# A change to a kernel

A Trainium2 kernel in raw Bass. Each change is traced through the code before it is run; then its result is given, and at the end why.

## The inputs

From the reference program:

~~~python
kernel_name = 'mk_adaln_d1_jaxref_r4_1663d6'
~~~

The reference program's inputs, by name, type and shape:

~~~text
L0_attn_hidden_states: float32 [2, 2048, 512]
L0_attn_in_proj_w: float32 [2048, 512]
L0_attn_conv_w: float32 [1024, 1, 4]
L0_attn_conv_b: float32 [1024]
L0_attn_x_proj_w: float32 [160, 1024]
L0_attn_dt_proj_w: float32 [1024, 128]
L0_attn_dt_proj_b: float32 [1024]
L0_attn_A_log: float32 [1024, 16]
L0_attn_D: float32 [1024]
L0_attn_out_proj_w: float32 [512, 1024]
L0_ffn_factors: float32 [8, 512, 512]
L0_ffn_bias: float32 [512]
L0_c: float32 [2, 512]
L0_wmod: float32 [512, 3072]
~~~

## The kernel

This version passes the check below. Parts that the changes do not touch are left out, as marked.

~~~python
from contextlib import ExitStack
import itertools
import math
import concourse.bass as bass
from concourse import mybir
F32 = mybir.dt.float32
ALU = mybir.AluOpType
ACT = mybir.ActivationFunctionType
P = 128
BATCH, SEQ, DIM = 2, 2048, 512
E, N, TAPS, RANK_DT = 1024, 16, 4, 128
RANK = 8
EPS = 1e-5
ROWS = 256
LB = ROWS // P
CHUNKS = BATCH * SEQ // ROWS
KD = DIM // P
KE = E // P
PAIRS = KE // 2
UNITS = N * PAIRS
STEPS = UNITS // 2
BANKS = 3
QUAD = 4
QUADS = UNITS // QUAD
UB_RING = 3
D_RING = 4
DVE_TAPS = 1
PE_TAPS = range(DVE_TAPS, TAPS - 1)
H_RING = 3
H_LATE = 3
M_AT = (2, 2)
IN_AT = ((2, 3, 4, 5, 7, 8, 9, 10), (1, 3, 4, 5, 8, 9, 10, 11))
# ... lines 33 to 43 stand in the diff
POOLED = FIRST_POOL + FOLD_POOL + EVERY_POOL * (CHUNKS - 2)
FINAL = CHUNKS - 1
CONV_B, DT_B, SKIP, A_AT = TAPS, TAPS + 1, TAPS + 2, TAPS + 3
CHAN = A_AT + N
SA, CA, SB, CB = range(4)
STAGED = [0, 1, 3, 4, 2, 5]
# ... lines 50 to 52 left out
NORMS = 2 + LB
# ... lines 54 to 56 left out
def wait(eng, sem, value):
    if value > 0:
        eng.wait_ge(sem, value)
# ... lines 60 to 62 left out
    return DVE_TAPS if c else TAPS - 1
def tap_start(c, q):
    return 2 * (PAIRS * c + q) * DVE_TAPS + 2 * (TAPS - 1 - DVE_TAPS) * (PAIRS if c else q)
def quad_of(unit):
    return unit // QUAD, unit % QUAD
def closes_pair(quad):
# ... lines 69 to 81 stand in the diff
def count(flags):
# ... lines 83 to 90 stand in the diff
    c, g = quad // QUADS, quad % QUADS
# ... lines 92 to 97 stand in the diff
    banks = []
    for unit in ALL_UNITS:
        banks.append(unit if unit < BANKS else banks[FREED[unit - BANKS]])
    return banks
def slot_table():
    slots, slot = [], 0
    for k in POOLED:
        if slot + k > P_RING:
# ... lines 106 to 109 left out
FIRST_SLOT = slot_table()
def slots_of(quad):
    return range(FIRST_SLOT[quad], FIRST_SLOT[quad] + POOLED[quad])
def turned_before(quad):
    before = quad - 1
    while before >= 0 and set(slots_of(quad)).isdisjoint(slots_of(before)):
        before -= 1
    return before + 1
def build(nc, x, win_m, xp_t, dt_t, wo_t, chan, cond_t, wmod, factors, bias, out):
    x_rows = x.rearrange("b (n t p) d -> b n p t d", t=LB, p=P)
    out_rows = out.rearrange("b (n t p) d -> b n p t d", t=LB, p=P)
# ... lines 121 to 124 left out
    bank_of, freed_as = bank_table(), FREED
    ffn_dram = nc.dram_tensor("ffn_scratch", (HALVES, P, 2 * DIM), F32).ap()
    wo_dram = nc.dram_tensor("wo_scratch", (PAIRS, P, 2 * DIM), F32).ap()
    bc_dram = nc.dram_tensor("bc_scratch", (2, 2, N * ROWS), F32).ap()
    with ExitStack() as ctx:
        def sb(name, shape):
            return ctx.enter_context(nc.sbuf_tensor(name, shape, F32))
        def bank(name):
            return ctx.enter_context(nc.psum_tensor(name, [P, 512], F32))
        def sem(name):
            return ctx.enter_context(nc.semaphore(name))
# ... lines 136 to 141 left out
        ident = sb("ident", [P, P])
# ... lines 143 to 150 left out
        small = sb("small", [P, 3, LB])
        bias_in = sb("bias_in", [P, KD])
        bias_col = sb("bias_col", [P, KD, BATCH])
        xa = sb("xa", [P, LB, DIM])
# ... lines 155 to 162 left out
        bc_s = tanh_s[0:2 * N, ROWS:2 * ROWS]
        stat_a = sb("stat_a", [P, LB, 6])
        mv_a = sb("mv_a", [P, LB, 2])
        nrm_a = sb("nrm_a", [P, 2, LB])
        dt = sb("dt", [P, DT_PAIRS, 2, ROWS])
        u = sb("u", [P, U_PAIRS, 2, ROWS])
        b_all = sb("b_all", [P, N, ROWS])
        c_all = sb("c_all", [P, N, ROWS])
# ... lines 171 to 176 stand in the diff
        column = sb("column", [P, N, KE])
        y_rows = sb("y_rows", [P, LB, E])
        xc = sb("xc", [P, LB, DIM])
        yg = sb("yg", [P, KE, ROWS])
        z2 = pre_z[:, 0:LB * DIM].rearrange("p (t d) -> p t d", t=LB)
        stat_c = sb("stat_c", [P, LB, 6])
        mv_c = sb("mv_c", [P, LB, 2])
        nrm_c = sb("nrm_c", [P, 2, LB])
# ... lines 185 to 191 left out
        cond_all = xc[:, :, :].rearrange("p t d -> p (t d)").rearrange("p (k b q) -> p k b q", k=KD, b=BATCH)
        decay = [bank(f"decay{i}") for i in range(BANKS)]
        y_bank = bank("y_bank")
        bank_a = [bank(f"bank_a{i}") for i in range(2)]
        bank_c = [bank(f"bank_c{i}") for i in range(2)]
        ub_made, decay_made, scanned = sem("ub_made"), sem("decay_made"), sem("scanned")
# ... lines 198 to 203 stand in the diff
        a_free = [sem(f"a_free{i}") for i in range(2)]
        c_full = [sem(f"c_full{i}") for i in range(2)]
        c_free = [sem(f"c_free{i}") for i in range(2)]
        xa_loaded, bn_a, stats_a, norm_a, z_a = sem("xa_loaded"), sem("bn_a"), sem("stats_a"), sem("norm_a"), sem("z_a")
        pre_made, tap_done, tapped, diag_made, tanh_h_made, skip_made = sem("pre_made"), sem("tap_done"), sem("tapped"), sem("diag_made"), sem("tanh_h_made"), sem("skip_made")
        pair_read = sem("pair_read")
        dt_made, u_made = sem("dt_made"), sem("u_made")
        h_loaded = [sem(f"h_loaded{i}") for i in range(H_TILES)]
        z_loaded = [sem(f"z_loaded{i}") for i in range(Z_TILES)]
        h_used, z_used = sem("h_used"), sem("z_used")
        bc_stored, h_copied = sem("bc_stored"), sem("h_copied")
        b_loaded = [sem(f"b_loaded{i}") for i in range(2)]
        c_loaded = [sem(f"c_loaded{i}") for i in range(2)]
        fac_added = sem("fac_added")
        ffn_loaded, bias_loaded, ffn_stored = sem("ffn_loaded"), sem("bias_loaded"), sem("ffn_stored")
        wo_scaled, ffn_scaled = sem("wo_scaled"), sem("ffn_scaled")
        wo_kept, wo_stored, ffn_kept, gate_turned = sem("wo_kept"), sem("wo_stored"), sem("ffn_kept"), sem("gate_turned")
        xc_loaded, bn_c, stats_c, norm_c, z_c = sem("xc_loaded"), sem("bn_c"), sem("stats_c"), sem("norm_c"), sem("z_c")
        tanh_g_made, out_stored = sem("tanh_g_made"), sem("out_stored")
        small_loaded, xp_loaded, wo_loaded = sem("small_loaded"), sem("xp_loaded"), sem("wo_loaded")
        stage_loaded = [sem(f"stage_loaded{i}") for i in range(2)]
        stage_used = [sem(f"stage_used{i}") for i in range(2)]
        consts_made, rate_exp, cond_tanh, prep = sem("consts_made"), sem("rate_exp"), sem("cond_tanh"), sem("prep")
        bias_scaled, mods_copied, mods_turned = sem("bias_scaled"), sem("mods_copied"), sem("mods_turned")
        b_spread, b_first, c_first = sem("b_spread"), sem("b_first"), sem("c_first")
        u_first, ub_first = sem("u_first"), sem("ub_first")
        sums_out, norm_l, shift_l, z_l, h2_made = sem("sums_out"), sem("norm_l"), sem("shift_l"), sem("z_l"), sem("h2_made")
        mods_made, rows_abs, rows_sign, rows_made, ident_set = sem("mods_made"), sem("rows_abs"), sem("rows_sign"), sem("rows_made"), sem("ident_set")
        a_jobs, a_frees, c_jobs = A_JOBS[0] * CHUNKS, A_FREES * CHUNKS, C_JOBS * (CHUNKS - 1)
        block = ctx.enter_context(nc.Block())
        def h_lane(c, q):
            return bank_c[q % 2] if c == 0 and q >= 2 else bank_a[q % 2]
        def rows_of(view, c):
            return view[c // PER, c % PER]
        def wait_u(eng, pairs):
            if pairs == 1:
                eng.wait_ge(u_first, 1)
            else:
                wait(eng, u_made, pairs - 1)
# ... lines 243 to 246 left out
        def _(sp):
# ... lines 248 to 251 left out
            def store_bc(c, par):
                sp.wait_ge(a_free[1], A_FREES * c + 4)
                sp.dma_start(bc_dram[par].rearrange("i (n r) -> (i n) r", n=N), bc_s[:, :]).then_inc(bc_stored, 16)
            def load_b(c, par, h):
                if c:
                    sp.wait_ge(ub_made, QUADS * c - 2 * (1 - h) - 1)
                    wait(sp, column_made, SEAM_COLUMNS * seam_count(c - 1))
                sp.wait_ge(bc_stored, 16 * c + 16)
                n0 = h * N // 2
                src = bc_dram[par, 0:1, n0 * ROWS:(n0 + N // 2) * ROWS].to_broadcast([P, N * ROWS // 2])
                sp.dma_start(b_all[:, n0:n0 + N // 2, :].rearrange("p n r -> p (n r)"), src).then_inc(b_loaded[h], 16)
            def load_c(c, par, h):
                if c:
                    sp.wait_ge(multiplied, products_after(UNITS * c - (1 if h else N // 2 + 1)))
                    sp.wait_ge(pooled, QUADS * c - 2 * (1 - h))
                sp.wait_ge(bc_stored, 16 * c + 16)
                n0 = h * N // 2
                src = bc_dram[par, 1:2, n0 * ROWS:(n0 + N // 2) * ROWS].to_broadcast([P, N * ROWS // 2])
                sp.dma_start(c_all[:, n0:n0 + N // 2, :].rearrange("p n r -> p (n r)"), src).then_inc(c_loaded[h], 16)
# ... lines 271 to 310 left out
            def load_quad(dst, i, at, loaded):
                src = bc_dram[0, i:i + 1, at * QUAD * ROWS:(at + 1) * QUAD * ROWS].to_broadcast([P, QUAD * ROWS])
                sp.dma_start(dst[:, at * QUAD:(at + 1) * QUAD, :].rearrange("p n r -> p (n r)"), src).then_inc(loaded, 16)
# ... lines 314 to 332 left out
            def load_xc(c):
# ... lines 334 to 336 left out
                wait(sp, out_stored, 16 * c)
# ... lines 338 to 400 left out
            for t in range(LB):
                sp.wait_ge(c_free[t], c_jobs + 2)
                sp.dma_start(rows_of(out_rows, FINAL)[:, t, :], xc[:, t, :]).then_inc(out_stored, 16)
# ... lines 404 to 406 left out
        def _(pool):
            pool.memset(ident[:, :], 1.0).then_inc(ident_set, 1)
# ... lines 409 to 418 left out
            def deviations(c, mv, nrm, done, normed, used):
                pool.wait_ge(done, c + 1)
                wait(pool, used, c)
# ... lines 422 to 428 left out
            def make_u(c, q):
                pair, k = PAIRS * c + q, slice(2 * q, 2 * q + 2)
                pool.wait_ge(dt_made, pair + 1)
                pool.tensor_tensor(u[:, pair % U_PAIRS, :, :], dt[:, pair % DT_PAIRS, :, :], hc[:, k, :], ALU.mult).then_inc(u_made, 1)
            def carry_seam(c, half):
                es = slice(KE // 2 * half, KE // 2 * (half + 1))
                pool.wait_ge(seam_decay, 2 * seam_count(c) - 1 + half)
                pool.wait_ge(carried, carries_after(UNITS * (c - 1) + N * es.stop // 2 - 1))
# ... lines 437 to 444 left out
            def make_ub(quad):
# ... lines 446 to 453 left out
                wait(pool, scanned, QUAD * (quad - UB_RING + 1))
# ... lines 455 to 458 left out
            def multiply_c(quad):
# ... lines 460 to 466 left out
                pool.wait_ge(scanned, last + 1)
                pool.wait_ge(carried, carries_after(last))
# ... lines 469 to 472 left out
            def add_factor(r):
                pool.wait_ge(ffn_loaded, 16)
                wait(pool, fac_added, 16 * (r - 1))
                pool.dma_start(ffn[:, :, :], fac_v[r], accum_op=ALU.add).then_inc(fac_added, 16)
            def keep_wo(i):
# ... lines 478 to 480 left out
                wait(pool, wo_stored, 16 * i)
# ... lines 482 to 487 left out
            def keep_ffn(i):
# ... lines 489 to 492 left out
                wait(pool, ffn_stored, 16 * i)
# ... lines 494 to 509 left out
            def one_round(c, par, la, lc):
                for g in range(QUADS):
# ... lines 512 to 543 left out
                    if la is not None and g == 12:
                        make_u(c + 1, 0)
                    if la is not None and (c + 1) % PER and g == 13:
# ... lines 547 to 550 left out
            for t in range(LB):
                pool.wait_ge(stats_c, FINAL + 1 + t)
                if t == 0:
                    pool.wait_ge(z_c, FINAL)
# ... lines 555 to 558 left out
        def _(act):
            def keep_carry(unit):
                quad, i = quad_of(unit)
                pair, n = parts(unit)
                q, k = pair % PAIRS, POOLED[quad]
                if on_dve(unit):
# ... lines 565 to 570 stand in the diff
                        return
# ... lines 572 to 577 stand in the diff
                if n == 0:
                    act.wait_ge(marked, pair + 1)
                if unit >= BANKS:
                    before = freed_as[unit - BANKS]
# ... lines 582 to 587 stand in the diff
                                          dt[:, pair % DT_PAIRS, j, :], ACT.Exp, scale=decay_rate[:, e, n:n + 1])
                last.then_inc(decay_made, 1)
            def mark_starts(pair):
                wait_u(act, pair + 1)
                act.activation(dt[:, pair % DT_PAIRS, :, 0], small[:, 2, :], ACT.Copy).then_inc(marked, 1)
            def normalize(c, nrm, src, dst, chain, done):
                act.wait_ge(chain, NORMS * c + NORMS)
                for t in range(LB):
                    last = act.activation(dst[:, t, :], src[:, t, :], ACT.Identity,
                                          bias=nrm[:, 1, t:t + 1], scale=nrm[:, 0, t:t + 1])
                last.then_inc(done, 1)
            def modulate(src, dst, j, b, shift, scale):
                for i in range(2):
                    k = 2 * j + i
                    last = act.activation(dst[:, k, :], src[:, i * ROWS:(i + 1) * ROWS], ACT.Identity,
                                          bias=mods[:, shift, k, b:b + 1], scale=mods[:, scale, k, b:b + 1])
# ... lines 604 to 606 left out
            def modulate_before(c, j):
# ... lines 608 to 611 left out
                modulate(bank_a[j], hT[c % H_RING], j, c // PER, SA, CA).then_inc(a_free[j], 1)
            def copy_h(c, q):
                i, bk = q % 2, h_lane(c, q)
                h = bk[:, :].rearrange("p (j r) -> p j r", j=2)
                pair = slice(2 * q, 2 * q + 2)
# ... lines 617 to 622 left out
                elif c:
                    act.wait_ge(tapped, PAIRS * (c - 1) + q - 1)
                step = 3 * (PAIRS * c + q)
                act.activation(pre[i][:, :, 0:TAPS - 1], hist[c // PER][:, pair, :], ACT.Copy).then_inc(h_copied, 1)
                act.activation(pre[i][:, :, TAPS - 1:], h, ACT.Copy).then_inc(h_copied, 1)
                act.wait_ge(h_copied, step + 1)
                act.activation(hist[c // PER][:, pair, :], h[:, :, ROWS - TAPS + 1:], ACT.Copy).then_inc(h_copied, 1)
                act.wait_ge(h_copied, step + 3)
                for j in range(2):
                    e = 2 * q + j
                    last = act.activation(h[:, j, :], h[:, j, :], ACT.Identity,
                                          bias=conv[:, e, TAPS:TAPS + 1], scale=conv[:, e, TAPS - 1:TAPS])
# ... lines 635 to 645 left out
            def skip(c, q):
                pair = PAIRS * c + q
                act.wait_ge(a_free[q % 2], A_FREES * c + 2 + q // 2)
                wait(act, skip_turned, pair - 1)
                for j in range(2):
                    e = 2 * q + j
                    last = act.activation(skipped[:, q % 2, j, :], hc[:, e, :], ACT.Identity, scale=ch[:, e, SKIP:SKIP + 1])
                last.then_inc(skip_made, 1)
            def copy_y(pair):
# ... lines 655 to 660 stand in the diff
                    act.wait_ge(c_full[q % 2], C_JOBS * (c - 1) + 3 + q // 2)
                elif q == 2:
                    act.wait_ge(wo_scaled, PAIRS)
                act.activation(y_rows[:, :, 2 * q * P:2 * (q + 1) * P], y_bank[:, :].rearrange("p (t e) -> p t e", t=LB),
                               ACT.Copy).then_inc(y_copied, 1)
            def copy_dt(c):
                act.wait_ge(a_full[0], A_JOBS[0] * c + 4)
                act.activation(dtr[:, :], bank_a[0][:, 0:ROWS], ACT.Copy).then_inc(a_free[0], 1)
            def copy_bc(c):
                act.wait_ge(a_full[1], A_JOBS[1] * c + 4)
                wait(act, bc_stored, 16 * c)
                act.activation(bc_s[:, :], bank_a[1][0:2 * N, 0:ROWS], ACT.Copy).then_inc(a_free[1], 1)
            def soft_dt(c, q):
                pair = PAIRS * c + q
                act.wait_ge(a_full[q % 2], A_JOBS[q % 2] * c + 5 + q // 2)
                wait_u(act, pair - DT_PAIRS + 1)
                wait(act, decay_made, N * (pair - DT_PAIRS + 1))
                for j in range(2):
                    e, src = 2 * q + j, bank_a[q % 2][:, j * ROWS:(j + 1) * ROWS]
                    last = act.activation(dt[:, pair % DT_PAIRS, j, :], src, ACT.Softplus, bias=ch[:, e, DT_B:DT_B + 1])
                last.then_inc(dt_made, 1)
            def add_seam(quad):
                c, g = quad // QUADS, quad % QUADS
# ... lines 684 to 686 left out
                act.activation(ub[:, quad % UB_RING, :, :, 0], carry[:, n:n + QUAD, 2 * q:2 * q + 2], ACT.Copy).then_inc(ub_seamed, 1)
            def make_column(c, q, ns=slice(0, N)):
                pair = PAIRS * c + q
                act.wait_ge(u_made, pair)
                if q == 0:
                    act.wait_ge(b_loaded[2 * ns.start // N], 16 * c + 16)
                wait(act, seam_added, SEAM_ADDS * (seam_count(c) - 1))
                for j in range(2):
                    last = act.activation(column[:, ns, 2 * q + j], b_all[:, ns, 0], ACT.Identity,
                                          scale=u[:, pair % U_PAIRS, j, 0:1])
                last.then_inc(column_made, 1)
            def seam_decays(c, half):
                act.wait_ge(dt_made, PAIRS * c + 2 * half + 2)
                wait(act, seam_made, 2 * seam_count(c - 1) - 1 + half if seam_count(c - 1) else 0)
# ... lines 701 to 704 left out
            def tanh_gate(c, q):
# ... lines 706 to 712 left out
                act.activation(tanh_s[:, :], bank_c[q % 2][:, :], ACT.Tanh, scale=0.5).then_inc(tanh_g_made, 1)
            def tanh_gate_last(q):
                act.wait_ge(a_full[q % 2], a_jobs + q // 2 + 1)
                if q == 0:
                    act.wait_ge(bc_stored, 16 * CHUNKS)
                    act.wait_ge(a_full[1], a_jobs)
                    act.wait_ge(c_free[1], C_JOBS * (FINAL - 1) + 2)
                else:
                    act.wait_ge(a_free[(q - 1) % 2], a_frees + (q - 1) // 2 + 1)
                act.activation(tanh_s[:, :], bank_a[q % 2][:, :], ACT.Tanh, scale=0.5).then_inc(tanh_g_made, 1)
# ... lines 723 to 733 left out
            def rows_absolute(i, factor):
                for b in range(BATCH):
                    act.wait_ge(rows_sign, BATCH * i + b + 1)
                    act.activation(bank_c[b][:, :], bank_c[b][:, :], ACT.Abs, scale=2.0 * factor).then_inc(rows_abs, 1)
            act.wait_ge(small_loaded, 32)
            act.activation(decay_rate[:, :, :], ch[:, :, A_AT:], ACT.Exp).then_inc(rate_exp, 1)
            act.activation(cond_s[:, :, :], cond[:, :, :], ACT.Tanh, scale=0.5).then_inc(cond_tanh, 1)
# ... lines 741 to 757 left out
            def one_round(c, par, la, lc):
                for s in range(STEPS):
                    a = s - H_LATE if c == 0 else s
                    step = STEPS * c + s
                    pair = 2 * step // N
# ... lines 763 to 795 left out
                    if lc is not None and s in (1, 3, 5):
# ... lines 797 to 799 left out
                    if la is not None:
# ... lines 801 to 814 left out
                        if s == 28 and (c + 1) % PER:
                            make_column(c + 1, 0, slice(0, N // 2))
                    if c + 2 < CHUNKS and s == 30:
                        z_before(c + 2)
                    if lc is not None:
                        if s == 22:
                            z_after(c - 1)
# ... lines 822 to 827 stand in the diff
                        tanh_gate_last({20: 0, 21: 1, 23: 2, 25: 3}[s])
            rounds(one_round)
            for i in range(UNITS * CHUNKS - BANKS, UNITS * CHUNKS):
                keep_carry(freed_as[i])
            copy_y(PAIRS * CHUNKS - 1)
            for t in range(LB):
                act.wait_ge(shift_l, t + 1)
                act.activation(z2[:, t, :], xc[:, t, :], ACT.Identity,
                               bias=nrm_c[:, 1, t:t + 1], scale=nrm_c[:, 0, t:t + 1]).then_inc(z_l, 1)
            for t in range(LB):
                act.wait_ge(a_full[t], a_jobs + 5)
                for k in range(KD):
                    made = act.activation(hT[(FINAL + 1) % H_RING][:, k, t * P:(t + 1) * P], bank_a[t][:, k * P:(k + 1) * P], ACT.Identity,
                                          bias=mods[:, SB, k, BATCH - 1:BATCH],
                                          scale=mods[:, CB, k, BATCH - 1:BATCH])
                made.then_inc(h2_made, 1)
        @block.tensor
        def _(pe):
            def turn_skip(pair):
                pe.wait_ge(skip_made, pair + 1)
                wait(pe, y_copied, pair)
                for j in range(2):
                    for t in range(LB):
                        at = (2 * t + j) * P
                        last = pe.matmul(y_bank[:, at:at + P], skipped[:, pair % 2, j, t * P:(t + 1) * P], ident[:, :],
                                         start=(j == 0 and t == 0), stop=False, is_transpose=True, skip_group_check=True)
                last.then_inc(skip_turned, 1)
            def turn_state(tile, last_of_pair):
                for j in range(2):
                    for t in range(LB):
                        at = (2 * t + j) * P
                        last = pe.matmul(y_bank[:, at:at + P], tile[:, j, t * P:(t + 1) * P], ident[:, :],
                                         start=False, stop=last_of_pair, is_transpose=True, skip_group_check=True)
                return last
            def turn_on_dve(unit):
                if on_dve(unit):
# ... lines 864 to 869 stand in the diff
                for i in range(k):
                    last = turn_state(state_p[:, slot + i, :, :], False)
                last.then_inc(turned_p, 1)
            def turn_closing(step):
                quad = step // 2
                if step % 2 == 0 and quad >= 2 and not closes_pair(quad - 2):
                    turn_on_pool(quad - 2)
                if step % 2 == 0 and quad and closes_pair(quad - 1):
                    turn_on_pool(quad - 1)
                    turn_on_dve(2 * step - 1)
            def turn_states(step):
                quad = step // 2
                first = quad % (N // QUAD) == 0
                if step % 2 and first:
                    turn_skip(quad // (N // QUAD))
                    turn_on_dve(2 * step - 2)
# ... lines 886 to 896 stand in the diff
                        last = pe.transpose(bank_a[j][:, i * ROWS + t * P:i * ROWS + (t + 1) * P],
                                            xa[:, t, k * P:(k + 1) * P], ident[:, :])
                last.then_inc(a_full[j], 1)
            def project_in(dst, tile, hTc, j):
                for k in range(KD):
                    last = pe.matmul(dst[:, j * ROWS:(j + 1) * ROWS], tile[:, k, :], hTc[:, k, :],
                                     start=(k == 0), stop=(k == KD - 1))
                return last
            def add_tap(c, q):
# ... lines 906 to 908 left out
                for j in range(2):
                    for i, k in enumerate(PE_TAPS):
                        last = pe.matmul(h_lane(c, q)[:, j * ROWS:(j + 1) * ROWS], tap_diag[:, i, 2 * q + j, :],
                                         pre[q % 2][:, j, k:k + ROWS], start=False, stop=(k == TAPS - 2),
                                         skip_group_check=True)
                last.then_inc(tapped, 1)
            def project_h(c, q, j):
                if j == 0 and c == 0 and q >= 2:
                    pe.wait_ge(mods_made, 2)
                elif j == 0:
# ... lines 919 to 923 left out
                for k in range(KD):
                    last = pe.matmul(h_lane(c, q)[:, j * ROWS:(j + 1) * ROWS], win_h[i % H_TILES][:, k, :], hT[c % H_RING][:, k, :],
                                     start=(k == 0 and j == 0), stop=(k == KD - 1), skip_group_check=True)
# ... lines 927 to 947 left out
            def expand_dt(c, q):
                pe.wait_ge(a_free[q % 2], A_FREES * c + 4)
                if q >= 2:
                    pe.wait_ge(dt_made, PAIRS * c + q - 1)
# ... lines 952 to 956 left out
            def project_gate(c, q, j):
                if j == 0:
                    wait(pe, c_free[q % 2], C_JOBS * c + q // 2)
# ... lines 960 to 987 left out
            def turn_z(c, j):
                pe.wait_ge(z_c, c + 1)
                pe.wait_ge(c_free[j], C_JOBS * c + 5)
                for i in range(2):
                    for t in range(LB):
                        k = 2 * j + i
                        last = pe.transpose(bank_c[j][:, i * ROWS + t * P:i * ROWS + (t + 1) * P],
                                            z2[:, t, k * P:(k + 1) * P], ident[:, :])
                last.then_inc(c_full[j], 1)
            def spread_bias(t, b):
                for k in range(KD):
                    pe.matmul(bank_c[t][:, k * P:(k + 1) * P], bias_col[:, k, b:b + 1].to_broadcast([P, P]), ident[:, :],
                              start=(k == 0), stop=False, is_transpose=True, skip_group_check=True)
            def turn_gate():
                pe.wait_ge(rows_made, 2 * BATCH)
                for k in range(KD):
                    for b in range(BATCH):
                        at = k * BATCH + b
                        last = pe.matmul(bank_c[0][:, at:at + 1], gb[0:BATCH, b, k * P:(k + 1) * P], ident[0:BATCH, 0:1],
# ... lines 1007 to 1016 left out
            def project_ffn(c, t, ks):
                for k in ks:
                    last = pe.matmul(bank_c[t][:, :], hT[c % H_RING][:, k, t * P:(t + 1) * P], ffn[:, k, :],
                                     start=False, stop=(k == KD - 1), skip_group_check=True)
                if k == KD - 1:
                    last.then_inc(c_full[t], 1)
            def project_gate_last(q, j):
# ... lines 1024 to 1029 stand in the diff
                pe.wait_ge(z_loaded[i % Z_TILES], 16 * (i // Z_TILES + 1))
                made = project_in(bank_a[q % 2], win_z[i % Z_TILES], hT[FINAL % H_RING], j)
                made.then_inc(a_full[q % 2] if j else z_used, 1)
            def turn_sums_last(q):
                pe.wait_ge(y_copied, PAIRS * FINAL + q + 1)
                pe.wait_ge(a_free[q % 2], a_frees + 2 + q // 2)
                for j in range(2):
                    for t in range(LB):
                        m = 2 * q + j
                        made = pe.transpose(bank_a[q % 2][:, j * ROWS + t * P:j * ROWS + (t + 1) * P],
                                            y_rows[:, t, m * P:(m + 1) * P], ident[:, :])
# ... lines 1041 to 1049 left out
            def turn_z_last(t):
                pe.wait_ge(z_l, t + 1)
                pe.wait_ge(a_free[t], a_frees + 4)
                for k in range(KD):
                    made = pe.transpose(bank_a[t][:, k * P:(k + 1) * P], z2[:, t, k * P:(k + 1) * P], ident[:, :])
                made.then_inc(a_full[t], 1)
            def spread_b(i):
                if i == 0:
                    pe.wait_ge(a_free[1], 4)
                for j in range(2):
                    n = 2 * i + j
                    last = pe.matmul(bank_c[i][:, j * ROWS:(j + 1) * ROWS], ident[0:2 * N, n:n + 1].to_broadcast([2 * N, P]),
# ... lines 1062 to 1117 left out
            def one_round(c, par, la, lc):
                for s in range(STEPS):
# ... lines 1120 to 1173 left out
                    if lc is not None:
# ... lines 1175 to 1178 left out
                    if lc is not None:
                        for q, at in enumerate((9, 10, 11, 12)):
                            if s == at:
                                project_out(c - 1, 0, q)
                        for q, at in enumerate((13, 15, 15, 15)):
                            if s == at:
# ... lines 1185 to 1188 left out
                        if s == 23:
                            ffn_bias(c - 1, 0)
                            project_ffn(c - 1, 0, (0,))
                        if s == 23:
                            project_ffn(c - 1, 0, (1, 2, 3))
                        if s == 26:
# ... lines 1195 to 1200 stand in the diff
                    if la is not None:
                        if 28 <= s <= 31:
                            project_gate(c, (s - 28) // 2, s % 2)
                    else:
                        if s in (17, 18, 20, 22):
                            q = {17: 0, 18: 1, 20: 2, 22: 3}[s]
# ... lines 1207 to 1218 left out
            turn_on_pool(QUADS * CHUNKS - 2)
            turn_on_pool(QUADS * CHUNKS - 1)
            turn_on_dve(UNITS * CHUNKS - 1)
# ... lines 1222 to 1226 left out
            for t in range(LB):
# ... lines 1228 to 1230 left out
            for t in range(LB):
                pe.wait_ge(h2_made, t + 1)
                for k in range(KD):
                    made = pe.matmul(bank_c[t][:, :], hT[(FINAL + 1) % H_RING][:, k, t * P:(t + 1) * P], ffn[:, k, :],
                                     start=False, stop=(k == KD - 1), skip_group_check=True)
                made.then_inc(c_full[t], 1)
        @block.vector
        def _(dve):
            def scan(unit):
                quad, i = quad_of(unit)
                bk = decay[bank_of[unit]]
                dve.wait_ge(decay_made, unit + 1)
                if unit < QUAD:
                    dve.wait_ge(ub_first, unit + 1)
                elif i == 0 and quad // QUADS % PER:
                    dve.wait_ge(ub_seamed, seamed_count(quad))
                elif i == 0:
# ... lines 1248 to 1253 stand in the diff
                    dst = state_p[:, FIRST_SLOT[quad] + i - on_pool(quad)[0], :, :].rearrange("p j r -> p (j r)")
                dve.tensor_tensor_scan(dst, bk[:, :],
                                       ub[:, quad % UB_RING, i, :, :].rearrange("p j r -> p (j r)"),
                                       0.0, ALU.mult, ALU.add).then_inc(scanned, 1)
            def multiply_c(unit):
                if not on_dve(unit):
                    return
                n, i, bk = unit % N, products_after(unit) - 1, decay[bank_of[unit]]
                if unit < QUAD:
                    dve.wait_ge(c_first, 16)
                elif unit % UNITS < N:
                    dve.wait_ge(c_loaded[2 * n // N], 16 * (unit // UNITS) + 16)
                wait(dve, turned_d, i - D_RING + 1)
                dve.wait_ge(scanned, unit + 1)
                dve.tensor_tensor(sc_d[:, i % D_RING, :, :], bk[:, :].rearrange("p (j r) -> p j r", j=2),
                                  c_all[:, n:n + 1, :].to_broadcast([P, 2, ROWS]), ALU.mult).then_inc(multiplied, 1)
            def stats(c, src, stat, bn, used):
                wait(dve, used, c)
                for t in range(LB):
                    last = dve.bn_stats(stat[:, t, :], src[:, t, :])
                last.then_inc(bn, 1)
            def means(c, stat, mv, bn, done, normed):
                dve.wait_ge(bn, c + 1)
                wait(dve, normed, NORMS * c)
                for t in range(LB):
                    last = dve.bn_aggr(mv[:, t, :], stat[:, t, :])
                last.then_inc(done, 1)
            def shifts(c, mv, nrm, normed):
                dve.wait_ge(normed, NORMS * c + 2)
                for t in range(LB):
# ... lines 1284 to 1288 left out
            def taps(c, q):
                bk = h_lane(c, q)
# ... lines 1291 to 1298 left out
            def silu_before(c, q):
                dve.wait_ge(tanh_h_made, PAIRS * c + q + 1)
                wait(dve, skip_made, PAIRS * (c - 1) + q + 1)
# ... lines 1302 to 1312 left out
            def silu_gate_last(q):
                if q == 0:
                    dve.wait_ge(c_full[1], C_JOBS * (FINAL - 1) + 5)
                dve.wait_ge(tanh_g_made, PAIRS * FINAL + q + 1)
# ... lines 1317 to 1319 left out
            def gate_sums_last(q):
                dve.wait_ge(a_full[q % 2], a_jobs + 3 + q // 2)
                part = yg[:, 2 * q:2 * q + 2, :].rearrange("p k r -> p (k r)")
                dve.tensor_tensor(part, bank_a[q % 2][:, :], part, ALU.mult).then_inc(a_free[q % 2], 1)
# ... lines 1324 to 1345 left out
            def copy_mods(i, kind):
                dve.wait_ge(mods_turned, i + 1)
                dst = mods[:, kind, :, :].rearrange("p k b -> p (k b)")
                one = 1.0 if kind in (CA, CB) else 0.0
                dve.tensor_scalar(dst, bank_c[i % 2][:, 0:KD * BATCH], one, None, ALU.add).then_inc(mods_made, 1)
# ... lines 1351 to 1362 left out
            def make_first_u():
                dve.wait_ge(dt_made, 1)
# ... lines 1365 to 1460 left out
            for t in range(LB):
# ... lines 1462 to 1466 left out
                if t == 0:
                    dve.wait_ge(stats_c, FINAL)
                dve.bn_stats(stat_c[:, t, :], xc[:, t, :]).then_inc(bn_c, 1)
                dve.wait_ge(bn_c, FINAL + 1 + t)
                if t == 0:
                    dve.wait_ge(norm_c, NORMS * FINAL)
# ... lines 1473 to 1480 left out
def kernel(**inputs):
# ... lines 1482 to 1487 left out
    at = {k.removeprefix("L0_"): np.asarray(v) for k, v in inputs.items()}
# ... lines 1489 to 1501 left out
~~~

## The check

Each version is built for the chip and then run in the instruction-level simulator with its race detector on. The run must end, and the outputs must be finite and agree with the reference within bounds. A version can fail by a data race, a semaphore race, a deadlock, NaN or inf, wrong values, a read of memory that it has not written, or a refusal by the build. The simulator fills memory that was never written with NaN and refuses most reads of bytes that still belong to an earlier tile. The race detector takes semaphore waits and drains, with what follows from them, as order. Queue order serves between TensorE's matmuls and transposes, except in the row-tile case below; on another engine it does not order a compute instruction's write after an earlier compute instruction's read, whatever the distance. It also counts as data races, when nothing orders them, two engines on one PSUM bank and 32-partition quadrant, reads included; two matmuls from different row tiles of one tiling mode into one bank and quadrant; and two Pool instructions in which different Q7 cores both read or both write the same 16 partitions, the cores being counted from each operand's start partition. A wait on an engine's compute instruction covers its earlier compute instructions. Most reads of SBUF or PSUM bytes last written under another tensor's name are refused, padding included.

## Change 1, to the kernel above

~~~diff
--- before.py
+++ after.py
@@ -33,11 +33,14 @@
 TAP_AT = ({5: 0, 7: 1, 10: 2, 12: 3}, {5: 0, 7: 1, 11: 2, 13: 3})
 ADD_AT = ({6: 0, 8: 1, 11: 2, 13: 3}, {6: 0, 8: 1, 12: 2, 14: 3})
 SILU_AT = ({7: 0, 9: 1, 12: 2, 14: 3}, {8: 0, 10: 1, 14: 2, 16: 3})
-P_RING = 8
+P_RING = 7
+A_RING = 1
+A_AT_UNIT = 0
+A_QUADS = (1, 2, 5, 6, 9, 10, 13, 14)
 U_PAIRS = 3
 H_TILES, Z_TILES = 3, 3
 DT_PAIRS = 5
-EVERY_POOL = (2, 2, 1, 1, 2, 2, 1, 2, 2, 2, 2, 1, 2, 2, 1, 1)
+EVERY_POOL = (2,1,1,1,2,1,1,2,2,1,1,1,2,2,1,1)
 FIRST_POOL = (2, 2, 1, 1, 2, 1, 1, 1, 1, 1, 1, 1, 1, 1, 1, 1)
 FOLD_POOL = (2, 2, 1, 1, 1, 1, 2, 1, 2, 2, 2, 1, 2, 2, 1, 1)
 PER = CHUNKS // BATCH
@@ -69,13 +72,18 @@
     return quad % (N // QUAD) == N // QUAD - 1
 def on_pool(quad):
     return range(POOLED[quad]) if closes_pair(quad) else range(QUAD - POOLED[quad], QUAD)
+def on_act(unit):
+    quad, i = quad_of(unit)
+    return quad >= QUADS and i == A_AT_UNIT and quad % QUADS in A_QUADS
 def on_dve(unit):
     quad, i = quad_of(unit)
-    return i not in on_pool(quad)
+    return i not in on_pool(quad) and not on_act(unit)
 def ends_pool(unit):
     quad, i = quad_of(unit)
     return i == on_pool(quad)[-1]
 def freed_at(unit):
+    if on_act(unit):
+        return (unit | 1) + 0.7
     if not on_dve(unit):
         return unit
     return (unit | 1) + (0.6 if unit % 2 else 0.5)
@@ -83,8 +91,9 @@
     return list(itertools.accumulate(int(flag) for flag in flags))
 ALL_UNITS = range(UNITS * CHUNKS)
 DVE_COUNT = count(on_dve(u) for u in ALL_UNITS)
+ACT_COUNT = count(on_act(u) for u in ALL_UNITS)
 FREED = sorted(ALL_UNITS, key=freed_at)
-CARRIED_COUNT = dict(zip(FREED, count(on_dve(u) or ends_pool(u) for u in FREED)))
+CARRIED_COUNT = dict(zip(FREED, count(on_dve(u) or on_act(u) or ends_pool(u) for u in FREED)))
 def seam_count(c):
     return c - c // PER
 def seamed_count(quad):
@@ -92,6 +101,8 @@
     return QUADS * (seam_count(c) - 1) + g + 1
 def products_after(unit):
     return DVE_COUNT[unit]
+def scaled_after(unit):
+    return ACT_COUNT[unit]
 def carries_after(unit):
     return CARRIED_COUNT[unit]
 def bank_table():
@@ -171,6 +182,8 @@
         ub = sb("ub", [P, UB_RING, QUAD, 2, ROWS])
         state_p = sb("state_p", [P, P_RING, 2, ROWS])
         sc_d = sb("sc_d", [P, D_RING, 2, ROWS])
+        state_a = sb("state_a", [P, A_RING, 2 * ROWS])
+        c_col = sb("c_col", [P, 2, LB, N])
         skipped = sb("skipped", [P, 2, 2, ROWS])
         carry = sb("carry", [P, N, KE])
         seam = sb("seam", [P, N, KE])
@@ -198,6 +211,8 @@
         turned_d, turned_p = sem("turned_d"), sem("turned_p")
         multiplied, pooled, carried = sem("multiplied"), sem("pooled"), sem("carried")
         skip_turned, y_copied = sem("skip_turned"), sem("y_copied")
+        state_turned, scaled_a, summed_a = sem("state_turned"), sem("scaled_a"), sem("summed_a")
+        c_turned, c_col_made = sem("c_turned"), sem("c_col_made")
         ub_seamed, seam_decay, seam_made, marked = sem("ub_seamed"), sem("seam_decay"), sem("seam_made"), sem("marked")
         seam_added, column_made = sem("seam_added"), sem("column_made")
         a_full = [sem(f"a_full{i}") for i in range(2)]
@@ -565,6 +580,10 @@
                     act.wait_ge(multiplied, products_after(unit))
                     src = decay[bank_of[unit]][:, :].rearrange("p (j r) -> p j r", j=2)[:, :, ROWS - 1]
                     dst = carry[:, n, 2 * q:2 * q + 2]
+                elif on_act(unit):
+                    act.wait_ge(scanned, unit + 1)
+                    src = state_a[:, (scaled_after(unit) - 1) % A_RING, :].rearrange("p (j r) -> p j r", j=2)[:, :, ROWS - 1]
+                    dst = carry[:, n, 2 * q:2 * q + 2]
                 else:
                     act.wait_ge(scanned, unit + 1)
                     if not ends_pool(unit):
@@ -572,6 +591,21 @@
                     src = state_p[:, FIRST_SLOT[quad]:FIRST_SLOT[quad] + k, :, ROWS - 1]
                     dst = carry[:, n + 1 - k:n + 1, 2 * q:2 * q + 2]
                 act.activation(dst, src, ACT.Copy).then_inc(carried, 1)
+            def scale_turned(unit):
+                i, n, par = scaled_after(unit), unit % N, unit // UNITS % 2
+                act.wait_ge(state_turned, i)
+                act.wait_ge(carried, carries_after(unit))
+                act.wait_ge(c_col_made, unit // UNITS)
+                for t in range(LB):
+                    cols = slice(2 * t * P, 2 * (t + 1) * P)
+                    last = act.activation(state_a[:, (i - 1) % A_RING, cols], decay[bank_of[unit]][:, cols], ACT.Identity,
+                                          scale=c_col[:, par, t, n:n + 1])
+                last.then_inc(scaled_a, 1)
+            def copy_c_column(c):
+                act.wait_ge(c_turned, c)
+                wait(act, scaled_a, scaled_after(UNITS * (c - 1) - 1))
+                act.activation(c_col[:, c % 2, :, :], bank_a[1][:, 0:LB * 2 * N].rearrange("p (t n) -> p t n", t=LB)[:, :, N:],
+                               ACT.Copy).then_inc(c_col_made, 1)
             def decays(unit):
                 pair, n = parts(unit)
                 bk = decay[bank_of[unit]]
@@ -582,6 +616,9 @@
                     keep_carry(before)
                     if on_dve(before):
                         act.wait_ge(carried, carries_after(before))
+                    if on_act(before):
+                        scale_turned(before)
+                        act.wait_ge(scaled_a, scaled_after(before))
                 for j in range(2):
                     e = 2 * (pair % PAIRS) + j
                     last = act.activation(bk[:, j * ROWS:(j + 1) * ROWS],
@@ -655,6 +692,7 @@
                 c, q = pair // PAIRS, pair % PAIRS
                 act.wait_ge(turned_p, N // QUAD * (pair + 1))
                 act.wait_ge(turned_d, products_after(N * (pair + 1) - 1))
+                wait(act, summed_a, scaled_after(N * (pair + 1) - 1))
                 if pair == 0:
                     act.wait_ge(stage_used[0], len(STAGED) // 2)
                 if c:
@@ -822,6 +860,8 @@
                         if s == 23:
                             act.wait_ge(mods_made, 4)
                             modulate_after(c - 1, 0)
+                    if la is not None and s == 30:
+                        copy_c_column(c + 1)
                     if la is not None and s == 31:
                         tanh_gate(c, 0)
                     if la is None and s in (20, 21, 23, 25):
@@ -864,6 +904,30 @@
                     i = products_after(unit)
                     pe.wait_ge(multiplied, i)
                     turn_state(sc_d[:, (i - 1) % D_RING, :, :], unit % N == N - 1).then_inc(turned_d, 1)
+            def turn_on_act(unit):
+                if on_act(unit):
+                    i, bk = scaled_after(unit), decay[bank_of[unit]]
+                    pe.wait_ge(scanned, unit + 1)
+                    for j in range(2):
+                        for t in range(LB):
+                            at = (2 * t + j) * P
+                            last = pe.matmul(bk[:, at:at + P], state_a[:, (i - 1) % A_RING, j * ROWS + t * P:j * ROWS + (t + 1) * P], ident[:, :],
+                                             start=(j == 0 and t == 0), stop=True, is_transpose=True, skip_group_check=True)
+                    last.then_inc(state_turned, 1)
+            def sum_on_act(unit):
+                if on_act(unit):
+                    i = scaled_after(unit)
+                    pe.wait_ge(scaled_a, i)
+                    for t in range(LB):
+                        cols = slice(2 * t * P, 2 * (t + 1) * P)
+                        last = pe.matmul(y_bank[:, cols], ident[:, :], state_a[:, (i - 1) % A_RING, cols],
+                                         start=False, stop=False, skip_group_check=True)
+                    last.then_inc(summed_a, 1)
+            def turn_c_column(c):
+                pe.wait_ge(dt_made, PAIRS * (c + 1))
+                for t in range(LB):
+                    last = pe.transpose(bank_a[1][:, 2 * t * N:2 * (t + 1) * N], bc_s[:, t * P:(t + 1) * P], ident[0:2 * N, 0:2 * N])
+                last.then_inc(c_turned, 1)
             def turn_on_pool(quad):
                 pe.wait_ge(pooled, quad + 1)
                 k, slot = POOLED[quad], FIRST_SLOT[quad]
@@ -886,11 +950,18 @@
                 if step % 2 or not first:
                     if step:
                         turn_on_dve(2 * step - 1)
+                    turn_on_act(2 * step)
+                    turn_on_act(2 * step + 1)
+                    if step:
+                        sum_on_act(2 * step - 2)
+                        sum_on_act(2 * step - 1)
                     turn_on_dve(2 * step)
             def turn_x(c, j):
                 pe.wait_ge(z_a, c + 1)
                 wait(pe, a_free[j], A_FREES * c)
                 wait(pe, dt_made, PAIRS * c)
+                if j and c >= 2:
+                    pe.wait_ge(c_col_made, c - 1)
                 for i in range(2):
                     for t in range(LB):
                         k = 2 * j + i
@@ -1024,6 +1095,7 @@
                 if j == 0 and q < 2:
                     pe.wait_ge(a_free[q], a_frees)
                     pe.wait_ge(dt_made, PAIRS * CHUNKS)
+                    pe.wait_ge(c_col_made, FINAL)
                 elif j == 0:
                     pe.wait_ge(a_free[q % 2], a_frees + 1)
                 i = KE * FINAL + 2 * q + j
@@ -1195,6 +1267,8 @@
                             project_ffn(c - 1, 1, (1, 2))
                         if s == 27:
                             project_ffn(c - 1, 1, (3,))
+                    if la is not None and s == 30:
+                        turn_c_column(c + 1)
                     if c + 2 < CHUNKS and s == 31:
                         turn_x(c + 2, 0)
                         turn_x(c + 2, 1)
@@ -1248,6 +1322,9 @@
                     dve.wait_ge(ub_made, quad)
                 if on_dve(unit):
                     dst = bk[:, :]
+                elif on_act(unit):
+                    wait(dve, summed_a, scaled_after(unit) - A_RING)
+                    dst = state_a[:, (scaled_after(unit) - 1) % A_RING, :]
                 else:
                     if i == on_pool(quad)[0]:
                         wait(dve, turned_p, turned_before(quad))
~~~

### Trace

1. The diff, in order.
   - Constants: P_RING 8 to 7; new A_RING=1, A_AT_UNIT=0, A_QUADS; a new EVERY_POOL.
   - `on_act`, `on_dve`, `freed_at`: a third class of unit, which also alters bank rotation.
   - `ACT_COUNT`, `CARRIED_COUNT`, `scaled_after`: new counts.
   - Tensors `state_a` and `c_col`; semaphores state_turned, scaled_a, summed_a, c_turned, c_col_made.
   - ACT: a `keep_carry` branch, `scale_turned`, `copy_c_column`, additions in `decays`, a wait in `copy_y`, a call at s == 30.
   - PE: `turn_on_act`, `sum_on_act`, `turn_c_column`, calls in `turn_states`, c_col_made waits in `turn_x` and `project_gate_last`, a call at s == 30.
   - DVE: `scan` writes `state_a` for the new units.

2. Which units are new. UNITS = 16*4 = 64, QUADS = 16, CHUNKS = 2*2048/256 = 16. `on_act` needs quad >= 16, i == 0 and quad % 16 in A_QUADS. Each such g has g % 4 equal to 1 or 2, so none closes a pair, and `on_pool` there is range(4-k, 4) with k of 1 or 2. Unit i = 0 is never a Pool unit, so the classes are disjoint. There are 8 units per chunk over 15 chunks, 120 in all. The first is quad 17, unit 68; the last is quad 254, unit 1016.

3. Bank rotation. Unit 68 is freed at 69.7. Quad 17 takes FOLD_POOL[1] = 2, so 69 is a DVE unit (69.6), and 70 and 71 belong to Pool. FREED reads 69, 68, 70, 71 at indices 68 to 71. `decays(71)` therefore takes the bank of 69, and `decays(72)` the bank of 68. For unit 1016 the taker is 1020, still inside the last chunk, so the three trailing `keep_carry` calls meet no new unit.

4. Is the bank of unit 68 safely shared? The scan reads it; `pe.wait_ge(scanned, unit + 1)` precedes the transposes into it. The first transpose has start, which clears the bank's written-bits, and the other three overwrite disjoint columns, as the Trainium skill's PSUM page describes for bits left clear. ACT then waits state_turned and reads; `act.wait_ge(scaled_a, scaled_after(before))` precedes the new decays. Each hand-over has a wait.

5. Is `state_a`, a ring of one, safe? The scan writes it, `keep_carry` reads its last columns after scanned, and PE reads it after scanned. `scale_turned` waits both state_turned and carried before overwriting it. `sum_on_act` waits scaled_a. The next scan, unit 72, waits summed_a >= scaled_after(72) - 1 = 1. Both reads and the rewrite precede that sum, so this closes.

6. Is the arithmetic right? After the transposes partition r, columns (2t+j)*P hold rows t, channel half j, and `y_bank` uses the same layout. The per-partition scale `c_col[:, par, t, n]` is C for that row and state index. A matmul by `ident` with start=False adds it. `copy_y` waits summed_a for the pair. The values fit.

7. Does the PE order make a cycle? The turn of 68 stands in `turn_states(34)`, its sum in `turn_states(35)`. The sum needs ACT's work inside `decays(72)`, which needs scanned 69 and the turn of step 34. No printed line makes that depend on step 35. The exact placement of `decays` in ACT's loop is left out.

8. The C column's source and bank. `turn_c_column(c+1)` waits dt_made >= PAIRS*(c+2), which covers the `soft_dt` reads of `bank_a[1]` for that chunk. `copy_bc`, which wrote `bc_s`, feeds the same chunk; its place in ACT's loop is left out. The next overwrite of `tanh_s` shown is `tanh_gate(c, 0)` at s == 31, after `copy_c_column` has waited c_turned. `turn_x(c+2, 1)` waits c_col_made >= c+1, and `project_gate_last` waits 15. The operands, [32,128] in and [128,32] out with ident[0:32, 0:32], are ordinary.

9. The parity guard in `copy_c_column`: `wait(act, scaled_a, scaled_after(UNITS * (c - 1) - 1))`. Middle trip c = 8: scaled_after(447), the uses through chunk 6, which is 8*6 = 48. The last earlier use of that parity is chunk 6, so it is right. Last trip c = 15: scaled_after(895) covers chunks 1 to 13, 104. Trip c = 2: scaled_after(63) = 0, and `wait` skips it.

10. First trip, c = 1: called at s == 30 of chunk 0 as `copy_c_column(c + 1)`. The index is 64*0 - 1 = -1. Does `scaled_after(-1)` give 0? It returns `ACT_COUNT[-1]`; `count` returns `list(itertools.accumulate(...))`, so -1 is a legal index and names the last element, the total, 120. `wait` tests only value > 0, so it emits `act.wait_ge(scaled_a, 120)`.

11. Who raises scaled_a? Only `scale_turned`, an ACT function, called from `decays`, once for each new unit. The first is inside `decays(72)`, in chunk 1, behind this wait in ACT's own stream. At chunk 0, s == 30, scaled_a is 0, since `on_act` excludes quads below 16. ACT therefore waits for increments it would itself issue later.

12. Is the call reached with c = 0? The guard is `la is not None and s == 30`. The other lookahead calls, such as `make_column(c + 1, ...)`, use la for chunk c + 1, and `scale_turned` for chunk 1 needs c_col_made >= 1, which only this trip gives. The `rounds` body is left out, but chunk 0 must look ahead to chunk 1. The rest follows: PE stops for lack of later decays, and Pool and DVE too.

13. Remaining places. SBUF: P_RING gives back 2 KiB, `state_a` takes 2 KiB, `c_col` 2*2*16*4 = 256 bytes per partition; the growth is small. `turn_x` for c < 2 skips the new wait, since no column copy has yet used the bank.

14. Weighing. The hand-overs of the new buffers carry waits, and no race or wrong value was found. The negative index makes ACT wait in chunk 0 for 120 increments that stand behind it in its own queue. It happens on every schedule, before any new unit is computed. The forecast is a hang.

Verdict before the run: it deadlocks (chance of passing: 3 in 100).

### Result

The version deadlocked.

~~~text
DeadlockException: Deadlock detected!
simulate(): machine quiescent with 27 timeline(s) still parked — deadlock:
  core 0 I-1174: parked on SemWait { wait: SyncWait { sync_type: semaphore, id: 107, ant_name: Some("carried"), wait_mode: sem_ge_imm, wait_value: Some(58), wait_reg: None }, receive_overhead_ns: 35 }
  core 0 I-12780: parked on SemWait { wait: SyncWait { sync_type: semaphore, id: 105, ant_name: Some("multiplied"), wait_mode: sem_ge_imm, wait_value: Some(44), wait_reg: None }, receive_overhead_ns: 29 }
  core 0 I-153: parked on SemWait { wait: SyncWait { sync_type: semaphore, id: 126, ant_name: Some("c_full1"), wait_mode: sem_ge_imm, wait_value: Some(1), wait_reg: None }, receive_overhead_ns: 0 }
  core 0 I-22319: parked on SemWait { wait: SyncWait { sync_type: semaphore, id: 101, ant_name: Some("decay_made"), wait_mode: sem_ge_imm, wait_value: Some(63), wait_reg: None }, receive_overhead_ns: 7 }
[cut]
~~~

## Trying a fix

Step 10 found it. "decay_made" 63 is `scan(62)` on DVE: ACT made 62 decays, then likely stopped in `copy_c_column(1)`; its own line is cut. `scaled_after` must return 0 below unit 0, which covers every caller; other printed callers pass no negative index.

~~~diff
--- before.py
+++ after.py
@@ -103,5 +103,5 @@
     return DVE_COUNT[unit]
 def scaled_after(unit):
-    return ACT_COUNT[unit]
+    return ACT_COUNT[unit] if unit >= 0 else 0
 def carries_after(unit):
     return CARRIED_COUNT[unit]
~~~

With 0 for index -1, `wait` emits nothing on the first trip, and no earlier column exists to protect; later trips keep their counts. The patch adds no space or semaphore. The risk is a second fault: the hand-overs of `state_a` and of the decay banks have not yet run, and `sum_on_act` makes PE wait for a later ACT step whose surrounding lines are left out. The printed waits look complete, so a pass is likelier. Chance of passing: 77 in 100.

The patched version passed the check.

The run confirms that a value of 0 for index -1 ends the hang, and that under this schedule the simulator finds no second fault in the hand-overs that had not run before. The patched version was not run on a chip. The patch cures the fault and gives up no part of the change and no overlap. The printed lines show no other place to mend.

## Why change 1 failed

The deciding rule comes from the code: Python answers a negative list index from the end of the list, so "nothing before" became the whole run's total, awaited by the engine that has still to produce it. A chip would hang as well (not run); the Trainium skill's page on debugging hangs names unsatisfiable semaphore waits as a cause. The kernel before the change had neither `scaled_after` nor this wait.

The trace in hindsight. The forecast was right; steps 10 and 11 decided it, and both hold. Recounts agree: 120 units, the last 1016; `scaled_after(447)` = 48 and `scaled_after(895)` = 104. Steps 7, 8 and 12 rested partly on left-out lines: the places of `decays` and of `copy_bc`, and the body of `rounds`. The parked count 63 supports step 12, since decays were made through unit 61 in chunk 0. ACT's own parked line is cut; that it stopped at this wait follows from the patch, which among the printed callers changes the value of this wait alone. The patched version keeps the buffers and hand-overs of steps 4 to 9, and the simulator found no race or wrong value in them.

To carry over. When a change takes a wait's value from a table at an index that reaches back from the current trip, evaluate that index on the first trips: a Python list answers a negative index within its length from its end. Here -1 gave the whole run's total, which the waiting engine itself must still produce.
